# A change to a kernel

A Trainium2 kernel in raw Bass. Each change is traced through the code before it is run; then its result is given, and at the end why.

## The inputs

From the reference program:

~~~python
kernel_name = 'mk_sandwich_d1_jaxref_r8_24f7d8'
_drawn_inputs = setup_inputs
def setup_inputs(seed: int=0):
    np.random.seed(seed)
    _w = jnp.asarray
    def _L0_attn_setup():
        import jax, jax.numpy as jnp
        import numpy as np
        DILATION_RATE = 4
        SEGMENT_SIZE = 64
        key = jax.random.key(seed)
        x = jax.random.normal(key, (4, 1024, 128), dtype=jnp.float32)
        return {'x': x}
    _L0_attn_in = _L0_attn_setup()
    def _L0_ffn_setup():
        import math
        import jax, jax.numpy as jnp
        import numpy as np
        B, T, D, H, E, K, S = (4, 512, 128, 256, 16, 2, 2)
        ROUTE_SCALE = 1.0
        def _swiglu(x, w1, w3, w2):
            return jax.nn.silu(x @ w1) * (x @ w3) @ w2
        key = jax.random.key(seed)
        ks = jax.random.split(key, 9)
        s = 0.02
        return {'x': jax.random.normal(ks[0], (B, T, D), jnp.float32), 'gate_w': jax.random.normal(ks[1], (D, E), jnp.float32) * s, 'gate_b': jnp.zeros((E,), jnp.float32), 'ew1': jax.random.normal(ks[2], (E, D, H), jnp.float32) * s, 'ew3': jax.random.normal(ks[3], (E, D, H), jnp.float32) * s, 'ew2': jax.random.normal(ks[4], (E, H, D), jnp.float32) * s, 'sw1': jax.random.normal(ks[5], (S, D, H), jnp.float32) * s, 'sw3': jax.random.normal(ks[6], (S, D, H), jnp.float32) * s, 'sw2': jax.random.normal(ks[7], (S, H, D), jnp.float32) * s}
    _L0_ffn_in = _L0_ffn_setup()
    _d = {'L0_attn_x': _L0_attn_in['x'], 'L0_ffn_gate_w': _L0_ffn_in['gate_w'], 'L0_ffn_gate_b': _L0_ffn_in['gate_b'], 'L0_ffn_ew1': _L0_ffn_in['ew1'], 'L0_ffn_ew3': _L0_ffn_in['ew3'], 'L0_ffn_ew2': _L0_ffn_in['ew2'], 'L0_ffn_sw1': _L0_ffn_in['sw1'], 'L0_ffn_sw3': _L0_ffn_in['sw3'], 'L0_ffn_sw2': _L0_ffn_in['sw2']}
    _x0 = _d['L0_attn_x']
    _d['L0_attn_x'] = jax.random.normal(jax.random.fold_in(jax.random.key(seed), 1), (4, 512, 128), dtype=_x0.dtype)
    del _x0
    return _d
def setup_inputs(seed=0):
    import zlib
    import numpy as np
    out = dict(_drawn_inputs(seed))
    spreads = {'L0_ffn_gate_b': (0.0, 0.1)}
    factors = {}
    for name, (base, spread) in spreads.items():
        noise = np.random.default_rng([zlib.crc32(name.encode()), seed]).standard_normal(out[name].shape)
        drawn = base * np.exp(spread * noise) if base else spread * noise
        out[name] = jnp.asarray(drawn.astype(out[name].dtype))
    for name, factor in factors.items():
        out[name] = (out[name] * factor).astype(out[name].dtype)
    return out
~~~

## The kernel

This version passes the check below. Parts that the changes do not touch are left out, as marked.

~~~python
from contextlib import ExitStack, nullcontext
import concourse.bass as bass
import numpy as np
from concourse import mybir
B, T, D, E, H, S = 4, 512, 128, 16, 256, 2
N = B * T
NT = N // 128
CAP = 320
CH = 8
CW = N // CH
HB = H // 128
SLOT_ROWS = (128, 128, 64)
HW = 132
EPS = 1e-5
UNASSIGNED = -1.0e38
BITS = (5, 5, 6, 5, 5, 6)
SHIFT = tuple(32 - sum(BITS[:k + 1]) for k in range(len(BITS)))
PAIRS = 2 * NT
HALF_UPS = 32
LATE_UPS = 1
EARLY_UPS = 4
BEFORE_SEARCH = 14
PER_DIGIT = 2
SU = S * HB
IN_SEARCH = BEFORE_SEARCH + PER_DIGIT * (len(BITS) - 1)
ZEROED = 32
AHEAD = 4
LISTS_AHEAD = 4
UNROLLED = 8
ADDED_BY_VECTOR = (2, 3)
IN_SECOND = 4
SCALED = (1, 2)
BY_SCALAR = 2
START = 4
C_ID, C_BLOCK, C_BEFORE, C_DELTA = 0, 128, 256, 384
C_IOTA = 512
C_EIX = C_IOTA + 384
C_PLACE = C_EIX + E
C_SPREAD = C_PLACE + 1
C_SLOT = C_SPREAD + E
C_GBASE = C_SLOT + 4
C_CBASE = C_GBASE + 1
C_ROWS = C_CBASE + 1
C_PAD = C_ROWS + 128
C_STEP = C_PAD + HW
C_ALL = C_STEP + CW
def constants():
    c = np.zeros((128, C_ALL), np.float32)
    p = np.arange(128)
    c[:, C_ID:C_ID + 128] = np.eye(128)
    same = p[:, None] // CH == p[None, :] // CH
    c[:, C_BLOCK:C_BLOCK + 128] = same
    c[:, C_BEFORE:C_BEFORE + 128] = same & (p[:, None] < p[None, :])
    c[:, C_DELTA:C_DELTA + 128] = np.eye(128) - np.eye(128, k=1)
    c[:, C_IOTA:C_IOTA + 384] = np.arange(384)
    c[:, C_EIX:C_EIX + E] = np.arange(E)
    c[:, C_PLACE] = p // CH + 1
    c[:, C_SPREAD:C_SPREAD + E] = p[:, None] == CH * np.arange(E)
    for k in range(3):
        c[:, C_SLOT + k] = p + 128 * k
    c[:, C_SLOT + 3] = p + CAP - 128
    c[:, C_GBASE] = CAP * (p // CH)
    c[:, C_CBASE] = NT // CH * (p % CH)
    c[:E, C_ROWS:C_ROWS + 128] = p[None, :] // CH == np.arange(E)[:, None]
    c[:, C_PAD + D] = -1.0
    m = np.arange(CW)
    row = NT * (64 * (m % 2) + m // 4) + m // 2 % 2
    c[:, C_STEP:C_STEP + CW] = np.diff(np.append(row, N - NT // CH * (CH - 1)))
    return c
def build(nc, x, gate_w, gate_b, ew1, ew3, ew2, sw1, sw3, sw2, consts, out):
    f32, bf16, f16, i32 = mybir.dt.float32, mybir.dt.bfloat16, mybir.dt.float16, mybir.dt.int32
    ALU, ACT, AX = mybir.AluOpType, mybir.ActivationFunctionType, mybir.AxisListType.X
    v, s_, g_ = nc.vector, nc.scalar, nc.gpsimd
    ctx = ExitStack()
    with ctx:
        def sb(name, shape, dt=f32):
            return ctx.enter_context(nc.sbuf_tensor(name, shape, dt))
        def sem(name):
            return ctx.enter_context(nc.semaphore(name))
        htab = nc.dram_tensor("htab", [N + 1, HW], f32).ap()
        ytab = nc.dram_tensor("ytab", [2 * N, D], f32).ap()
        def tiled(ap):
            v = ap.rearrange("(a q rp r2) d -> r2 rp q a d", q=64, rp=2, r2=2)
            return [[v[r2][rp] for rp in range(2)] for r2 in range(2)]
        def tiles(buf):
            v = buf[:, :, :].rearrange("p (a rp) d -> p rp a d", rp=2)
            return [[v[64 * r2:64 * r2 + 64, rp] for rp in range(2)] for r2 in range(2)]
        cst = sb("cst", [128, C_ALL])
        steps_of_rows = cst[:, C_STEP:C_STEP + CW]
        def by_partition(table, first, tiles_):
            return table[first:first + N, :].rearrange("(p t) d -> p t d", t=NT)[:, tiles_]
        xs_in = sb("x_in", [128, NT, D])
        xn = sb("xn", [128, NT, D + 2])
        y = sb("y", [128, 2 * NT, D])
        xnT, P = y[:, 0:NT, :], y[:, NT:2 * NT, :]
        x1 = sb("x1", [128, NT, D])
        h = sb("h", [128, NT, HW])
        hT = sb("hT", [128, NT * 128])
        ones = sb("ones", [128, 2])
        zeros = sb("zeros", [128, 512])
        idle = sb("idle", [128, 512], bf16)
        bn = [sb(f"bn{k}", [128, NT, 6]) for k in range(4)]
        mv = [sb(f"mv{k}", [128, NT, 2]) for k in range(4)]
        var = [sb(f"var{k}", [128, NT]) for k in range(4)]
        rstd = [sb(f"rstd{k}", [128, NT]) for k in range(4)]
        nmean = [sb(f"nmean{k}", [128, NT]) for k in range(4)]
        shift = [sb(f"shift{k}", [128, NT]) for k in range(4)]
        lsum = sb("lsum", [128, NT])
        lsq = sb("lsq", [128, NT])
        half = sb("half", [128, 4])
        lg = sb("lg", [128, NT, E])
        mx = sb("mx", [128, NT])
        ex = sb("ex", [128, NT, E])
        sc = sb("sc", [128, NT, E])
        inv = sb("inv", [128, NT])
        top = sb("top", [128, NT, 8])
        pick = sb("pick", [128, NT, 8], mybir.dt.uint32)
        ohp = sb("ohp", [128, PAIRS, E], bf16)
        prod = sb("prod", [128, PAIRS, E])
        kv = sb("kv", [128, PAIRS])
        flip = sb("flip", [128, PAIRS], i32)
        code = sb("code", [128, PAIRS], i32)
        digit_i = sb("digit_i", [128, len(BITS), PAIRS], i32)
        digit = sb("digit", [128, len(BITS), PAIRS, 2], bf16)
        chosen = sb("chosen", [128, PAIRS, 2], bf16)
        digit_of = sb("digit_of", [128, E], bf16)
# ... lines 127 to 144 left out
        gw = sb("gw", [128, E])
        wmP = sb("wmP", [128, 2, E, CH])
        onesb = sb("onesb", [128, 128], bf16)
        beforef = cst[:, C_BEFORE:C_BEFORE + 128]
# ... lines 149 to 159 left out
        K = sb("K", [128, CW])
# ... lines 161 to 170 left out
        R = sb("R", [128, CW + 1], f16)
# ... lines 172 to 193 left out
        total = xn[:, :, 0:D]
        res = xs_in
        bank = [ctx.enter_context(nc.psum_tensor(f"bank{i}", [128, 512], f32)) for i in range(8)]
        P_BANK, BASE_BANK = (4, 4, 7), 7
        G_BANK, U_BANK = (1, 2), (3, 5)
        UP_BANK = [3, 5, 6, 7, 0, 1, 2, 4] + [(3, 5, 0, 1)[u % 4] for u in range(HALF_UPS - 8 - LATE_UPS)] + [6] * LATE_UPS
        GATE_PARTS, GATE_BANK = ((0, 3), (3, 4)), (2, 4)
        SUM_BANK = (4, 0, 7, 1)
        def group(b, last=False):
            return slice(8 * (b // 2) + b % 2, 8 * (b // 2) + 8, 2) if last else slice(4 * b, 4 * b + 4)
        def group_tiles(b, last=False):
            return range(NT)[group(b, last)]
        def attended_pair(t):
            return bank[4 + (t // 2) % 4][:, 0:2 * (D + 2)].rearrange("p (t d) -> p t d", t=2)
        def attended(t):
            return attended_pair(t)[:, t % 2, :]
        def of_slot(ap, j):
            return ap[:, bass.ds(j, 1)]
        def load_x(eng, r2):
            for half_ in range(2):
                a = CH // 2 * half_
                for rp in range(2):
                    eng.dma_start(tiles(xs_in)[r2][rp][:, a:a + CH // 2], tiled(x)[r2][rp][:, a:a + CH // 2]).then_inc(s_x[half_], 16)
        s_id, s_const, s_w, s_bias = sem("identity_loaded"), sem("constants_loaded"), sem("weights_loaded"), sem("bias_loaded")
        s_x = [sem("x_first_half_loaded"), sem("x_second_half_loaded")]
        s_zero, s_pad, s_hw = sem("zeros_set"), sem("pad_row_written"), sem("htab_written")
        s_half, s_set = sem("half_set"), sem("fills_set")
        s_var = [sem(f"var{k}_ready") for k in range(4)]
        s_r = [sem(f"rstd{k}_ready") for k in range(4)]
        s_sh1, s_idle, s_xnv = sem("attn_shift_ready"), sem("idle_set"), sem("xn_by_vector_ready")
        s_hv, s_scaled = sem("last_h_ready"), sem("attention_scaled")
        s_last = sem("last_tiles_ready")
        s_fin4 = sem("last_result_ready")
        s_xn, s_xt, s_xtc = sem("xn_ready"), sem("x_transposed"), sem("xT_copied")
        s_sc, s_ex, s_pv, s_x1 = sem("scores_ready"), sem("probs_ready"), sem("attn_ready"), sem("x1_ready")
        s_h, s_ht, s_htc, s_lg = sem("h_ready"), sem("h_transposed"), sem("hT_copied"), sem("logits_ready")
        s_lmx, s_gex = sem("logits_centred"), sem("gate_exp_ready")
        s_h1 = sem("choices_in_h")
        s_nct = sem("expert_counts_ready")
        s_lval, s_spread, s_list = sem("list_values_ready"), sem("list_spread"), sem("list_ready")
        s_wm, s_kt = sem("masked_logits_ready"), sem("expert_major_ready")
        s_reach, s_cnt, s_found = sem("levels_reached"), sem("counts_ready"), sem("digit_found")
        s_bc, s_same, s_thr = sem("digit_broadcast"), sem("matches_ready"), sem("threshold_rows_ready")
        s_tables, s_lgc, s_asg = sem("small_tables_ready"), sem("logits_copied"), sem("assignments_ready")
        s_bcc, s_tok0, s_tkf = sem("digit_copied"), sem("first_tokens_of_slots"), sem("slot_positions")
        s_xg, s_kv, s_K = sem("gathered_rows_cleared"), sem("chosen_logits_ready"), sem("expert_major_copied")
        s_up, s_sil, s_gu, s_w2m = sem("shared_up_done"), sem("shared_silu_done"), sem("shared_gu_done"), sem("mean_w2_ready")
        s_eq, s_eqt, s_R, s_D, s_Dc = (sem("ties_counted"), sem("tie_totals"), sem("rows_ready"), sem("differences_ready"),
                                       sem("differences_copied"))
        s_ge, s_G, s_tok = sem("slots_compared"), sem("prefix_rows_ready"), sem("tokens_of_slots")
        s_wl = [sem(f"expert_weights{k}_loaded") for k in range(AHEAD)]
        s_gat = [sem(f"rows{k}_gathered") for k in range(AHEAD)]
        s_sct = [sem(f"rows{k}_scattered") for k in range(AHEAD)]
        s_dst = sem("destinations_ready")
        s_lone = sem("last_third_tile_scattered")
        s_gt, s_gtc = sem("gathered_transposed"), sem("gathered_T_copied")
        s_eu, s_es, s_eg, s_ed, s_yc = (sem("expert_up_done"), sem("expert_silu_done"), sem("expert_gu_done"),
# ... lines 251 to 255 left out
        s_n4, s_fin, s_out = sem("result_normed"), sem("result_ready"), sem("out_written")
        s_v, s_dv = sem("vector_step"), sem("vector_end_step")
        counts_from_start = (s_gt, s_dst, s_yc, s_y1, s_gtc, s_eg, s_ed, s_tok, s_tok0, s_tkf, s_G)
        def repeated(eng, n, body):
            def from_(i, k):
                with eng.If(i + k < n):
                    body(i + k, k % AHEAD)
                    if k + 1 < UNROLLED:
                        from_(i, k + 1)
            with eng.Fori(0, E - UNROLLED + 1, UNROLLED) as i:
                from_(i, 0)
        def only(eng, n, j):
            return eng.If(n > j) if j > 1 else nullcontext()
        def places(eng, n, body):
            def from_(j):
                with eng.If(n > j):
                    body(j, j % AHEAD)
                    if j + 1 < E:
                        from_(j + 1)
            body(0, 0), body(1, 1)
            from_(2)
        def columns(k):
            first = 3 * k - k % 2
            return slice(first, first + 3)
        def full_columns(k):
            return slice(3 * k, 3 * k + 2)
        def paired_column(k):
            return 3 * (k - k % 2) + 2
        def place_of(m, k):
            return 3 * k + m if m < 2 else paired_column(k)
        def own_rows(m, k):
            return slice(0, SLOT_ROWS[m]) if m < 2 or not k % 2 else slice(128 - SLOT_ROWS[m], 128)
        def slots(m, k):
            return slice(128 * m, 128 * m + 128) if m < 2 or not k % 2 else slice(CAP - 128, CAP)
        def gathered(j, k):
            return loaded(j, k) if not k % 2 else 32 // AHEAD * (j - k) + 32
        def loaded(j, k):
            return 48 // AHEAD * (j - k) + 48
        def scattered(eng, n):
            eng.wait_ge(s_lone, 16)
            for k in range(AHEAD):
                eng.wait_ge(s_sct[k], (48 if k % 2 else 32) * ((n + AHEAD - 1 - k) // AHEAD) + ZEROED)
        def load_results(eng, choice):
            for half_ in range(2):
                at = slice(8 * half_, 8 * half_ + 8)
                eng.dma_start(y[:, NT * choice + at.start:NT * choice + at.stop, :],
                              by_partition(ytab, N * choice, at)).then_inc(s_yl[half_], 16)
        def store(eng, g, r2):
            eng.wait_ge(s_fin, g + 1) if g < B - 1 else eng.wait_ge(s_fin4, 1)
            a = group(g, True).start // 2
            eng.dma_start(tiled(out)[r2][g % 2][:, a:a + 4], tiles(res)[r2][g % 2][:, a:a + 4]).then_inc(s_out, 16)
        def in_use(eng):
            return eng.value_load(elist_i[0:1, E:E + 1], min_val=2, max_val=E)
        block = ctx.enter_context(nc.Block())
# ... lines 310 to 328 left out
            def load_weights(j, k):
                e = sp.value_load(elist_i[0:1, bass.ds(j, 1)], min_val=0, max_val=E - 1)
                sp.wait_ge(s_ed, j + 1 - AHEAD + START)
                sp.dma_start(w1e[:, k], ew1[bass.ds(e, 1)].rearrange("o d h -> d (o h)")).then_inc(s_wl[k], 16)
                sp.dma_start(w3e[:, k], ew3[bass.ds(e, 1)].rearrange("o d h -> d (o h)")).then_inc(s_wl[k], 16)
                sp.dma_start(w2e[:, k], ew2[bass.ds(e, 1)].rearrange("o (k p) d -> p (o k) d", p=128)).then_inc(s_wl[k], 16)
# ... lines 335 to 342 left out
        def _(pool):
# ... lines 344 to 348 left out
            def normalise(k, b, shifted):
                q = group(b, k == 3)
                seen = (3 if k == 3 else 2) * b
                pool.wait_ge(s_var[k], b + 1)
                g_.tensor_tensor(rstd[k][:, q], var[k][:, q], half[:], ALU.pow).then_inc(s_r[k], 1)
                if shifted:
                    pool.wait_ge(s_r[k], seen + 1)
                    g_.tensor_tensor(shift[k][:, q], nmean[k][:, q], rstd[k][:, q], ALU.mult).then_inc(s_r[k], 1)
            for b in range(B):
                normalise(0, b, b < BY_SCALAR)
# ... lines 359 to 363 left out
            pool.wait_ge(s_r[1], B)
            g_.tensor_tensor(shift[1][:], mv[1][:, :, 0], rstd[1][:], ALU.mult).then_inc(s_sh1, 1)
            pool.wait_ge(s_const, 16)
            g_.tensor_copy(levels[:], cst[:, C_IOTA + 2:C_IOTA + 66])
# ... lines 368 to 390 left out
            def gather_rows(rows_at, place, counted):
                g_.indirect_dma_start(
                    out=xg[:, place, :], out_offset=None, in_=htab[:, :],
                    in_offset=bass.IndirectOffsetOnAxis(ap=rows_at, axis=0),
                    bounds_check=last_token, oob_is_err=False).then_inc(s_gat[counted], 16)
            def gather(j, k):
                pool.wait_ge(s_gt, j + 1 - AHEAD + START)
                pool.wait_ge(s_dst, j + 1 - AHEAD + START)
                pool.wait_ge(s_hw, 64)
                for m in range(2):
                    pool.wait_ge((s_tok0, s_tok)[m], j + 1 + START)
                    gather_rows(tok[:, 3 * j + m:3 * j + m + 1], 3 * k + m, k)
            def gather_pair(j, k):
                if j == 0:
                    pool.wait_ge(s_tok, 2 + START)
                else:
                    with pool.If(n > j + 1):
                        pool.wait_ge(s_tok, j + 2 + START)
                pool.wait_ge(s_gt, j + 2 - AHEAD + START)
                pool.wait_ge(s_dst, j + 2 - AHEAD + START)
                pool.wait_ge(s_hw, 64)
                gather_rows(tok[:, 3 * j + 2:3 * j + 3], 3 * k + 2, k)
            def scatter_rows(rows, place, signal):
                g_.indirect_dma_start(
                    out=ytab[:, :], out_offset=bass.IndirectOffsetOnAxis(ap=dst[0:rows, place:place + 1], axis=0),
                    in_=ye[0:rows, place, :], in_offset=None,
                    bounds_check=last_result, oob_is_err=False).then_inc(signal, 16)
# ... lines 418 to 440 left out
            def scatter_and_gather(j, k):
                scatter(j, k)
                if j + AHEAD + 1 < E:
                    with only(pool, n, j + AHEAD + 1):
                        gather(j + AHEAD + 1, (k + 1) % AHEAD)
                        if k % 2:
                            gather_pair(j + AHEAD + 1, (k + 1) % AHEAD)
# ... lines 448 to 455 left out
        def _(ac):
            load_x(ac, 1)
            ac.dma_start(cst[:, 0:128], consts[:, 0:128]).then_inc(s_id, 16)
            def norm(k, t, dst_, src):
                return s_.activation(dst_, src, ACT.Identity, bias=shift[k][:, t:t + 1], scale=rstd[k][:, t:t + 1])
            def norm_x(b):
                ac.wait_ge(s_r[0], 2 * b + 2)
                for t in range(4 * b, 4 * b + 4):
                    last = norm(0, t, xn[:, t, 0:D], xs_in[:, t, :])
                last.then_inc(s_xn, 1)
            def copy_xT(b):
                ac.wait_ge(s_xt, b + 1)
                s_.activation(xnT[:, 4 * b:4 * b + 4, :], bank[b % 2][:, :], ACT.Identity).then_inc(s_xtc, 1)
            def exponentials(b):
                ac.wait_ge(s_sc, b + 1)
                ac.wait_ge(s_set, 1)
                sc4 = bank[2 + b % 2][:, :].rearrange("p (t k) -> p t k", t=4)
                for r2 in range(2):
                    q = slice(64 * r2, 64 * r2 + 64)
                    s_.activation(P[q, 4 * b:4 * b + 4, q], sc4[q, :, q], ACT.Exp, scale=float(D) ** -0.5).then_inc(s_ex, 1)
            def norm_h(b):
                ac.wait_ge(s_r[2], 2 * b + 2)
                for t in range(4 * b, 4 * b + 4):
                    last = norm(2, t, h[:, t, 0:D], x1[:, t, :])
                last.then_inc(s_h, 1)
            def copy_hT(b):
                ac.wait_ge(s_ht, b + 1)
                s_.activation(hT[:, 512 * b:512 * b + 512], bank[b % 2][:, :], ACT.Identity).then_inc(s_htc, 1)
            norm_x(0), norm_x(1), copy_xT(0), copy_xT(1), exponentials(0), exponentials(1), copy_xT(2)
            copy_xT(3), exponentials(2), exponentials(3)
            def gate_exponentials(part_):
                ac.wait_ge(s_lmx, part_ + 1)
                q = slice(4 * GATE_PARTS[part_][0], 4 * GATE_PARTS[part_][1])
                s_.activation(ex[:, q, :], sc[:, q, :], ACT.Exp).then_inc(s_gex, 1)
            ac.wait_ge(s_w, 64)
            s_.activation(w2m[:], w2s[:], ACT.Identity, scale=1.0 / S).then_inc(s_w2m, 1)
            def scale_attended(b):
                ac.wait_ge(s_r[1], b + 1)
                for t in group_tiles(b):
                    ins = s_.activation(x1[:, t, :], attended(t)[:, 0:D], ACT.Identity, scale=rstd[1][:, t:t + 1])
                    if t % 2:
                        ins.then_inc(s_scaled, 1)
            scale_attended(1), norm_h(0), scale_attended(2), copy_hT(0), norm_h(1), copy_hT(1)
            norm_h(2), copy_hT(2), copy_hT(B - 1)
            gate_exponentials(0)
            gate_exponentials(1)
            s_.preload_act_table(ACT.Silu)
            def activate_up(u):
                at, half_ = u // 2, slice(256 * (u % 2), 256 * (u % 2) + 256)
                ac.wait_ge(s_up, u + 1)
                s_.activation(gu[:, at, half_], bank[UP_BANK[u]][:, 0:256], ACT.Silu)
                s_.activation(upc[:, at, half_], bank[UP_BANK[u]][:, 256:512], ACT.Identity).then_inc(s_sil, 1)
            for u in range(HALF_UPS):
                activate_up(u)
                if u == BEFORE_SEARCH + 4 * PER_DIGIT - 1:
                    ac.wait_ge(s_kt, 1)
                    s_.activation(K[:, :].rearrange("p (q rp r2) -> p rp r2 q", rp=2, r2=2),
                                  bank[4][:, 0:CW].rearrange("p (rp r2 q) -> p rp r2 q", rp=2, r2=2), ACT.Identity).then_inc(s_K, 1)
            n = in_use(ac)
            def copy_gathered(j, k):
                ac.wait_ge(s_gt, j + 1 + START)
                s_.activation(xgT[:, k % 2], bank[0][:, 0:CAP], ACT.Identity).then_inc(s_gtc, 1)
            def hidden(j, k):
                for hb in range(HB):
                    ac.wait_ge(s_eu, 2 * j + hb + 1)
                    s_.activation(sile[:, hb], bank[G_BANK[hb]][:, 0:CAP], ACT.Silu).then_inc(s_es, 1)
            def weigh(j, k):
                ac.wait_ge(s_ed, j + 1 + START)
                ac.wait_ge(s_dst, j + 1 + START)
                for m in range(3):
                    own, place = own_rows(m, k), place_of(m, k)
                    at = place - columns(k).start
                    last = s_.activation(ye[own, place], bank[6][own, 128 * m:128 * m + 128], ACT.Identity,
                                         scale=wslot[own, k, at:at + 1])
                    if m == 0:
                        last.then_inc(s_y1, 1)
                last.then_inc(s_yc, 1)
            copy_gathered(0, 0)
            def expert(j, k):
                hidden(j, k)
                if j + 1 < E:
                    with only(ac, n, j + 1):
                        copy_gathered(j + 1, (k + 1) % AHEAD)
                weigh(j, k)
            places(ac, n, expert)
            scattered(ac, n)
            load_results(ac, 1)
            for b in range(B - 1):
                ac.wait_ge(s_r[3], 3 * b + 3)
                for i, t in enumerate(group_tiles(b, True)):
                    last = norm(3, t, total[:, t, :], bank[SUM_BANK[b]][:, 128 * i:128 * i + 128])
                last.then_inc(s_n4, 1)
            ac.wait_ge(s_r[3], 3 * B)
            for i, t in enumerate(group_tiles(B - 1, True)):
                ac.wait_ge(s_last, i + 1)
                last = s_.activation(res[:, t, :], total[:, t, :], ACT.Identity, bias=shift[3][:, t:t + 1])
            last.then_inc(s_fin4, 1)
            store(ac, B - 1, 1)
        @block.vector
        def _(dv):
            done = [0]
            def link(ins):
                done[0] += 1
                ins.then_inc(s_v, 1)
                dv.wait_ge(s_v, done[0])
            def mark(ins):
                done[0] += 1
                ins.then_inc(s_v, 1)
                return done[0]
            ended = [0]
            def end_link(ins):
                ended[0] += 1
                ins.then_inc(s_dv, 1)
                dv.wait_ge(s_dv, ended[0])
            def stats(k, b, src):
                for i, t in enumerate(group_tiles(b, k == 3)):
                    last = v.bn_stats(bn[k][:, t, :], src(i, t))
                wait = end_link if k == 3 else link
                wait(last)
                for t in group_tiles(b, k == 3):
                    last = v.bn_aggr(mv[k][:, t, :], bn[k][:, t, :])
                wait(last)
                q = group(b, k == 3)
                if k != 1:
                    v.tensor_scalar(nmean[k][:, q], mv[k][:, q, 0], -1.0, None, ALU.mult)
                    v.tensor_scalar(var[k][:, q], mv[k][:, q, 1], EPS, None, ALU.add).then_inc(s_var[k], 1)
            def over_tiles(ap, nt):
                return ap.rearrange("p (o e) -> p o e", o=1).broadcast_to([128, nt, E])
            v.memset(idle[:], 0.0).then_inc(s_idle, 1)
            for b in range(B):
                dv.wait_ge(s_x[b // 2], 64)
                stats(0, b, lambda i, t: xs_in[:, t, :])
            for b in range(BY_SCALAR, B):
                dv.wait_ge(s_r[0], BY_SCALAR + b + 1)
                for t in group_tiles(b):
                    last = v.tensor_scalar(xn[:, t, 0:D], xs_in[:, t, :], mv[0][:, t, 0:1], rstd[0][:, t:t + 1],
                                           ALU.subtract, ALU.mult)
                last.then_inc(s_xnv, 1)
            def residual_stream(b, half_):
                if b in SCALED:
                    q = slice(4 * b + 2 * half_, 4 * b + 2 * half_ + 2)
                    dv.wait_ge(s_scaled, 2 * (b - SCALED[0]) + half_ + 1)
                    return v.tensor_tensor(x1[:, q, :], x1[:, q, :], xs_in[:, q, :], ALU.add)
                for t in group_tiles(b)[2 * half_:2 * half_ + 2]:
                    last = v.scalar_tensor_tensor(x1[:, t, :], attended(t)[:, 0:D], rstd[1][:, t:t + 1], xs_in[:, t, :],
                                                  ALU.mult, ALU.add)
                return last
            for b in range(B + 1):
                if b < B:
                    q = group(b)
                    dv.wait_ge(s_pv, b + 1)
                    for t in (4 * b, 4 * b + 2):
                        last = v.tensor_copy(lsum[:, t:t + 2], attended_pair(t)[:, :, D])
                    copied = mark(last)
                    for t in group_tiles(b):
                        last = v.bn_stats(bn[1][:, t, :], attended(t)[:, 0:D])
                    counted = mark(last)
                    dv.wait_ge(s_v, copied)
                    v.scalar_tensor_tensor(lsq[:, q], lsum[:, q], EPS * 16, lsum[:, q], ALU.mult, ALU.mult)
                if b:
                    dv.wait_ge(s_r[1], b)
                    residual_stream(b - 1, 0)
                if b < B:
                    dv.wait_ge(s_v, counted)
                    for t in group_tiles(b):
                        last = v.bn_aggr(mv[1][:, t, :], bn[1][:, t, :])
                    averaged = mark(last)
                if b:
                    residual_stream(b - 1, 1).then_inc(s_x1, 1)
                if b < B:
                    dv.wait_ge(s_v, averaged)
                    v.tensor_tensor(var[1][:, q], lsq[:, q], mv[1][:, q, 1], ALU.add).then_inc(s_var[1], 1)
                if b:
                    dv.wait_ge(s_x1, b)
                    stats(2, b - 1, lambda i, t: x1[:, t, :])
            dv.wait_ge(s_r[2], 2 * B - 1)
            for t in group_tiles(B - 1):
                last = v.tensor_scalar(h[:, t, 0:D], x1[:, t, :], mv[2][:, t, 0:1], rstd[2][:, t:t + 1],
                                       ALU.subtract, ALU.mult)
            last.then_inc(s_hv, 1)
            dv.wait_ge(s_bias, 16)
            wrote = {}
            def part_of(part_):
                b0, b1 = GATE_PARTS[part_]
                q = slice(4 * b0, 4 * b1)
                nt = 4 * (b1 - b0)
                return q, bank[GATE_BANK[part_]][:, 0:E * nt].rearrange("p (t e) -> p t e", e=E), \
                    lambda ap: ap[:, q].rearrange("p (t o) -> p t o", o=1).broadcast_to([128, nt, E])
            def largest(part_):
                q, logits, over_experts = part_of(part_)
                dv.wait_ge(s_lg, GATE_PARTS[part_][1])
                wrote["largest", part_] = mark(v.tensor_reduce(mx[:, q], logits, AX, ALU.max))
            def centred(part_):
                q, logits, over_experts = part_of(part_)
                dv.wait_ge(s_v, wrote["largest", part_])
                v.tensor_tensor(sc[:, q, :], logits, over_experts(mx), ALU.subtract).then_inc(s_lmx, 1)
                v.tensor_copy(lg[:, q, :], logits).then_inc(s_lgc, 1)
            def summed(part_):
                q, logits, over_experts = part_of(part_)
                dv.wait_ge(s_gex, part_ + 1)
                wrote["summed", part_] = mark(v.tensor_reduce(mx[:, q], ex[:, q, :], AX, ALU.add))
            def inverted(part_):
                q, logits, over_experts = part_of(part_)
                dv.wait_ge(s_v, wrote["summed", part_])
                wrote["inverted", part_] = mark(v.reciprocal(inv[:, q], mx[:, q]))
            def divided(part_):
                q, logits, over_experts = part_of(part_)
                dv.wait_ge(s_v, wrote["inverted", part_])
                wrote["divided", part_] = mark(v.tensor_tensor(sc[:, q, :], ex[:, q, :], over_experts(inv), ALU.mult))
            def biased(part_):
                q, logits, over_experts = part_of(part_)
                dv.wait_ge(s_v, wrote["divided", part_])
                wrote["biased", part_] = mark(v.tensor_tensor(sc[:, q, :], sc[:, q, :],
                                                              over_tiles(bias[:], len(range(NT)[q])), ALU.add))
            def best(part_):
                dv.wait_ge(s_v, wrote["biased", part_])
                for t in range(NT)[part_of(part_)[0]]:
                    last = v.max(top[:, t, :], sc[:, t, :])
                wrote["best", part_] = mark(last)
            def picked(part_, tiles_):
                dv.wait_ge(s_v, wrote["best", part_])
                for t in tiles_:
                    last = v.max_index(pick[:, t, :], top[:, t, :], sc[:, t, :])
                return last
# ... lines 680 to 698 left out
            def extract(ks):
                for k in ks:
                    last = v.tensor_scalar(digit_i[:, k], code[:], SHIFT[k], (1 << BITS[k]) - 1, ALU.logical_shift_right,
                                           ALU.bitwise_and)
                link(last)
                q = slice(ks[0], ks[-1] + 1)
                twice = digit_i[:, q, :].rearrange("p k (n o) -> p (k n) o", o=1).broadcast_to([128, PAIRS * len(ks), 2])
                link(v.tensor_scalar(digit[:, q].rearrange("p k n o -> p (k n) o"), twice, 1.0, None, ALU.add))
            def reach(k):
                n_levels = 1 << BITS[k]
                of_pair = digit[:, k].rearrange("p n (j o) -> p n j o", j=1).broadcast_to([128, PAIRS, n_levels // 2, 2])
                level = levels[:, 0:n_levels].rearrange("p (n j o) -> p n j o", n=1, o=2).broadcast_to(
                    [128, PAIRS, n_levels // 2, 2])
                v.tensor_tensor(reached[:, k % 2, 0:PAIRS * n_levels].rearrange("p (n j o) -> p n j o", n=PAIRS, o=2),
                                of_pair, level, ALU.is_ge).then_inc(s_reach, 1)
            def mask(k):
                of_pair = digit[:, k].rearrange("p n (j o) -> p n j o", j=1).broadcast_to([128, PAIRS, E // 2, 2])
                before = ohp if k == 0 else same
                link(v.tensor_tensor(masked[:, :, :].rearrange("p n (j o) -> p n j o", o=2),
                                     before[:, :, :].rearrange("p n (j o) -> p n j o", o=2), of_pair, ALU.mult))
            def counts(k):
                return bank[6][0:E, 0:1 << BITS[k]]
            def find(k):
                dv.wait_ge(s_cnt, k + 1)
                v.tensor_scalar(junk_d[:, 0, 0:1 << BITS[k]], counts(k), room[:, 0:1] if k else float(CAP), None,
                                ALU.is_ge, ALU.add, accum_out=found[:, k:k + 1]).then_inc(s_found, 1)
            def leave(k):
                dv.wait_ge(s_found, k + 1)
                link(v.scalar_tensor_tensor(junk_d[:, 1, 0:1 << BITS[k]], cst[0:E, C_IOTA:C_IOTA + (1 << BITS[k])],
                                            found[:, k:k + 1], counts(k), ALU.is_equal, ALU.mult, accum_out=past[:, 0:1]))
                if k:
                    link(v.tensor_tensor(room[:], room[:], past[:], ALU.subtract))
                else:
                    link(v.tensor_scalar(room[:], past[:], -1.0, float(CAP), ALU.mult, ALU.add))
            def match(k):
                dv.wait_ge(s_bc, k + 1)
                v.tensor_scalar(digit_of[:], bank[7][:, 0:E], 1.0, None, ALU.add).then_inc(s_bcc, 1)
                dv.wait_ge(s_bcc, k + 1)
                for c in range(2):
                    q = slice(NT * c, NT * c + NT)
                    v.tensor_tensor(same[:, q, :], masked[:, q, :], over_tiles(digit_of[:], NT), ALU.is_equal).then_inc(s_same, 1)
                dv.wait_ge(s_same, 2 * k + 2)
# ... lines 741 to 761 left out
            link(v.scalar_tensor_tensor(at_place[:], rank[:], cst[:, C_PLACE:C_PLACE + 1], used[:], ALU.is_equal,
                                        ALU.mult, accum_out=lval[:, 0:1]))
            v.tensor_scalar(lspread[:], cst[:, C_SPREAD:C_SPREAD + E], lval[:, 0:1], None, ALU.mult).then_inc(s_lval, 1)
            find(4), leave(4), match(4), mask(5)
            dv.wait_ge(s_thr, 1)
# ... lines 767 to 778 left out
            v.tensor_scalar(above[:], K[:], least, None, ALU.is_gt, ALU.add, accum_out=tot[:, 0:1])
            v.tensor_scalar(ties[:], K[:], least, None, ALU.is_equal, ALU.add, accum_out=tot[:, 1:2]).then_inc(s_eq, 1)
            dv.wait_ge(s_eq, 1)
            one = ones[:, 0:1].broadcast_to([128, CW])
# ... lines 783 to 795 left out
            def compare(j, k):
                dv.wait_ge(s_G, j - 1 + START)
                v.tensor_scalar(ge[:, k % 2], cst[:, C_IOTA:C_IOTA + 384], of_slot(e320, j), gstart[:, 0:1],
                                ALU.add, ALU.is_ge).then_inc(s_ge, 1)
            def positions(j, m, k):
                at = 256 * (m % 2)
                slot = C_SLOT + (3 if m == 2 and k % 2 else m)
                v.scalar_tensor_tensor(junk[:, m], bank[P_BANK[m]][:, at:at + CW], cst[:, slot:slot + 1],
                                       steps_of_rows, ALU.is_le, ALU.mult,
                                       accum_out=tokf[:, bass.ds(3 * j + m, 1)]).then_inc(s_tkf, 1)
            def indices(j, m, count_):
                dv.wait_ge(s_tkf, 3 * j + m + count_ + START)
                return v.tensor_tensor(tok[:, bass.ds(3 * j + m, count_)], tokf[:, bass.ds(3 * j + m, count_)],
                                       bank[BASE_BANK][:, 256 + m:256 + m + count_], ALU.add)
# ... lines 810 to 837 left out
            def product(at):
                v.tensor_tensor(gu[:, at, :], gu[:, at, :], upc[:, at, :], ALU.mult).then_inc(s_gu, 1)
            def expert(j, k):
                if j + LISTS_AHEAD < E:
# ... lines 842 to 845 left out
                v.tensor_scalar(ne1[:, k], xg[:, mine, D], of_slot(elist, j), None, ALU.not_equal)
                v.tensor_tensor(wdiff[:, k], xg[:, mine, D + 2], xg[:, mine, D + 1], ALU.subtract).then_inc(s_v, 3)
                dv.wait_ge(s_v, steps + 6 * j + 3)
                v.tensor_tensor(wdiff[:, k], wdiff[:, k], ne1[:, k], ALU.mult).then_inc(s_v, 3)
                dv.wait_ge(s_v, steps + 6 * j + 6)
                dv.wait_ge(s_yc, j + 1 - AHEAD + START)
                v.tensor_tensor(wslot[:, k], wdiff[:, k], xg[:, mine, D + 1], ALU.add)
                if k % 2 == 0:
                    dv.wait_ge(s_sct[k], 32 // AHEAD * (j - k) + ZEROED)
                    dv.wait_ge(s_sct[k + 1], 48 // AHEAD * (j - k) + ZEROED)
                else:
                    dv.wait_ge(s_sct[k], 48 // AHEAD * (j - k) + ZEROED)
                dv.wait_ge(s_tok, j + 1 + START)
                full, paired, own = full_columns(k), paired_column(k), own_rows(2, k)
                first = k % 2
                v.scalar_tensor_tensor(dst[:, full], ne1[:, k, first:first + 2], float(N), tok[:, bass.ds(3 * j, 2)],
                                       ALU.mult, ALU.add)
                third = paired - columns(k).start
                v.scalar_tensor_tensor(dst[own, paired:paired + 1], ne1[own, k, third:third + 1], float(N),
                                       tok[own, bass.ds(3 * j + paired - 3 * k, 1)], ALU.mult, ALU.add).then_inc(s_dst, 1)
                for hb in range(HB):
                    dv.wait_ge(s_es, 2 * j + hb + 1)
                    v.tensor_tensor(gue[:, hb], sile[:, hb], bank[U_BANK[hb]][:, 0:CAP], ALU.mult).then_inc(s_eg, 1)
                if j == 1:
                    for at in range(IN_SECOND):
# ... lines 871 to 877 left out
            def end_stats(b):
                dv.wait_ge(s_sum, b + 1)
                stats(3, b, lambda i, t: bank[SUM_BANK[b]][:, 128 * i:128 * i + 128])
            def residual(b):
                q = group(b, True)
                dv.wait_ge(s_n4, b + 1)
                v.tensor_tensor(res[:, q, :], total[:, q, :], x1[:, q, :], ALU.add).then_inc(s_fin, 1)
# ... lines 885 to 889 left out
            residual(0)
            end_stats(2), end_stats(3), residual(1)
            dv.wait_ge(s_r[3], 3 * B - 2)
            for i, t in enumerate(group_tiles(B - 1, True)):
                v.scalar_tensor_tensor(total[:, t, :], bank[SUM_BANK[B - 1]][:, 128 * i:128 * i + 128],
                                       rstd[3][:, t:t + 1], x1[:, t, :], ALU.mult, ALU.add).then_inc(s_last, 1)
            residual(2)
        @block.tensor
        def _(pe):
            t_ = nc.tensor
            def keep_clock(bank_, times):
                for _i in range(times):
                    t_.matmul(bank[bank_][:], idle[:, 0:128], idle[:], start=True, stop=True)
            def transpose_x(b):
                pe.wait_ge(s_xn, b + 1) if b < BY_SCALAR else pe.wait_ge(s_xnv, b + 1 - BY_SCALAR)
                if b == 0:
                    pe.wait_ge(s_id, 16)
                else:
                    pe.wait_ge(s_xtc, max(b - 1, 1)) if b >= 2 else None
                for t in range(4):
                    last = t_.transpose(bank[b % 2][:, 128 * t:128 * t + 128], xn[:, 4 * b + t, 0:D], ident)
                last.then_inc(s_xt, 1)
            def scores(b):
                pe.wait_ge(s_xtc, b + 1)
                if b >= 2:
                    pe.wait_ge(s_ex, 2 * (b - 1))
                for t in range(4):
                    xt = xnT[:, 4 * b + t, :]
                    last = t_.matmul(bank[2 + b % 2][:, 128 * t:128 * t + 128], xt, xt, start=True, stop=True)
                last.then_inc(s_sc, 1)
            def attend(b):
                pe.wait_ge(s_ex, 2 * (b + 1))
                if b >= 2:
                    pe.wait_ge(s_x1, b - 1)
                for t in range(4 * b, 4 * b + 4):
                    last = t_.matmul(attended(t), P[:, t, :], xn[:, t, :], start=True, stop=True)
                last.then_inc(s_pv, 1)
            def transpose_h(b):
                pe.wait_ge(s_h, b + 1) if b < B - 1 else pe.wait_ge(s_hv, 1)
                pe.wait_ge(s_htc, b - 1) if b >= 2 else pe.wait_ge(s_xtc, b + 3)
                for t in range(4):
                    last = t_.transpose(bank[b % 2][:, 128 * t:128 * t + 128], h[:, 4 * b + t, 0:D], ident)
                last.then_inc(s_ht, 1)
            def gate(b):
                pe.wait_ge(s_htc, b + 1)
                part_ = b // 3
                for t in range(4 * b, 4 * b + 4):
                    at = E * (t - 4 * GATE_PARTS[part_][0])
                    last = t_.matmul(bank[GATE_BANK[part_]][:, at:at + E], hT[:, 128 * t:128 * t + 128], gw[:],
                                     start=True, stop=True)
                last.then_inc(s_lg, 1)
            pe.wait_ge(s_idle, 1)
            with pe.Fori(0, 8):
                keep_clock(7, 4)
            transpose_x(0), transpose_x(1), scores(0), scores(1), attend(0), transpose_x(2)
            attend(1), transpose_x(3), scores(2), scores(3)
            keep_clock(0, 4)
            attend(2)
            keep_clock(0, 14)
            attend(3)
            keep_clock(3, 4)
            pe.wait_ge(s_w, 64)
            def up_gate(u):
                c, k, at = u // (2 * SU), u // 2 % SU, 512 * (u // (2 * SU)) + 256 * (u % 2)
                used_by = [w for w in range(u) if UP_BANK[w] == UP_BANK[u]]
                if used_by:
                    pe.wait_ge(s_sil, used_by[-1] + 1)
                elif UP_BANK[u] in GATE_BANK:
                    pe.wait_ge(s_lgc, GATE_BANK.index(UP_BANK[u]) + 1)
                elif UP_BANK[u] in (5, 6, 7):
                    pe.wait_ge(s_x1, 3 if UP_BANK[u] == 5 else 4)
                t_.matmul(bank[UP_BANK[u]][:, 0:256], w1s[:, k // HB, 128 * (k % HB):128 * (k % HB) + 128],
                          hT[:, at:at + 256], start=True, stop=True)
            def up_linear(u):
                k, at = u // 2 % SU, 512 * (u // (2 * SU)) + 256 * (u % 2)
                t_.matmul(bank[UP_BANK[u]][:, 256:512], w3s[:, k // HB, 128 * (k % HB):128 * (k % HB) + 128],
                          hT[:, at:at + 256], start=True, stop=True).then_inc(s_up, 1)
            def ups(first, end):
                for u in range(first, end):
                    up_gate(u), up_linear(u)
            def count(k):
                n_levels = 1 << BITS[k]
                pe.wait_ge(s_reach, k + 1)
                for c in range(2):
                    if k:
                        pe.wait_ge(s_same, 2 * k - 1 + c)
                    for p in range(NT * c, NT * c + NT):
                        last = t_.matmul(bank[6][0:E, 0:n_levels], (same if k else ohp)[:, p, :],
                                         reached[:, k % 2, n_levels * p:n_levels * p + n_levels],
                                         start=p == 0, stop=p == PAIRS - 1)
                last.then_inc(s_cnt, 1)
            def broadcast(k):
                pe.wait_ge(s_found, k + 1)
                t_.matmul(bank[7][:, 0:E], found[:, k:k + 1].broadcast_to([E, 128]), id16[:], start=True,
                          stop=True).then_inc(s_bc, 1)
            def threshold(half_):
                pe.wait_ge(s_found, 3 * half_ + 3)
                for m in range(3):
                    last = t_.matmul(bank[2][:, 300 + half_:301 + half_], rows_of[:, m],
                                     found[:, 3 * half_ + m:3 * half_ + m + 1], start=m == 0, stop=m == 2)
                last.then_inc(s_thr, 1)
            def down(t, k):
                g, i = 2 * (t // 8) + t % 2, t // 2 % 4
                t_.matmul(bank[SUM_BANK[g]][:, 128 * i:128 * i + 128],
                          gu[:, SU * (t // 4) + k, 128 * (t % 4):128 * (t % 4) + 128],
                          w2m[:, k, :], start=i == 0 and k == 0, stop=False)
# ... lines 996 to 1015 left out
            def beside(k):
                first = BEFORE_SEARCH + PER_DIGIT * k
                up_gate(first), broadcast(k)
                if k == 4:
                    threshold(0)
                up_linear(first), ups(first + 1, first + PER_DIGIT)
# ... lines 1022 to 1051 left out
            def prefixes(j, k):
                pe.wait_ge(s_ge, j + 1)
                pe.wait_ge(s_tok, j + START)
                for m in range(3):
                    at = 256 * (m % 2)
                    t_.matmul(bank[P_BANK[m]][:, at:at + CW], ge[:, k % 2, slots(m, k)], Dl[:, 0:CW], start=True, stop=True)
                    last = t_.matmul(bank[BASE_BANK][:, 256 + m:257 + m], ge[:, k % 2, slots(m, k)], Dl[:, CW:CW + 1],
                                     start=True, stop=True)
                last.then_inc(s_G, 1)
# ... lines 1061 to 1070 left out
            def transpose_gathered(j, k):
                pe.wait_ge(s_gat[k], gathered(j, k))
                pe.wait_ge(s_gtc, j + START)
                for m, rows in enumerate(SLOT_ROWS):
                    own = own_rows(m, k)
                    last = t_.transpose(bank[0][:, 128 * m:128 * m + rows], xg[own, place_of(m, k), 0:D], ident[own, own])
                last.then_inc(s_gt, 1)
            def expert_up(j, k):
                pe.wait_ge(s_wl[k], loaded(j, k))
                pe.wait_ge(s_gtc, j + 1 + START)
                pe.wait_ge(s_eg, 2 * j + START)
                for hb in range(HB):
                    t_.matmul(bank[G_BANK[hb]][:, 0:CAP], w1e[:, k, 128 * hb:128 * hb + 128], xgT[:, k % 2], start=True, stop=True)
                    t_.matmul(bank[U_BANK[hb]][:, 0:CAP], w3e[:, k, 128 * hb:128 * hb + 128], xgT[:, k % 2],
                              start=True, stop=True).then_inc(s_eu, 1)
# ... lines 1086 to 1097 left out
            def expert(j, k):
                expert_up(j, k)
                with pe.If(j + LISTS_AHEAD < n):
                    prefixes(j + LISTS_AHEAD, k + LISTS_AHEAD)
                with pe.If(j + 1 < n):
                    transpose_gathered(j + 1, (k + 1) % AHEAD)
                expert_down(j, k)
# ... lines 1105 to 1107 left out
            def downs(c):
                for k in range(SU):
                    pe.wait_ge(s_gu, SU * c + k + 1)
                    for t in range(4 * c, 4 * c + 4):
                        down(t, k)
# ... lines 1113 to 1127 left out
_INS = ["L0_attn_x", "L0_ffn_gate_w", "L0_ffn_gate_b", "L0_ffn_ew1", "L0_ffn_ew3", "L0_ffn_ew2",
        "L0_ffn_sw1", "L0_ffn_sw3", "L0_ffn_sw2"]
def kernel(**inputs):
# ... lines 1131 to 1136 left out
    for name in _INS:
# ... lines 1138 to 1141 left out
        args.append(nc.dram_tensor(f"in_{name}", a.shape, _mybir.dt.from_np(a.dtype), kind="ExternalInput").ap())
    arrays["in_constants"] = constants()
    args.append(nc.dram_tensor("in_constants", (128, C_ALL), _mybir.dt.float32, kind="ExternalInput").ap())
    args.append(nc.dram_tensor("out_0", (N, D), _mybir.dt.float32, kind="ExternalOutput").ap())
# ... lines 1146 to 1149 left out
~~~

## The check

Each version is built for the chip and then run in the instruction-level simulator with its race detector on. The run must end, and the outputs must be finite and agree with the reference within bounds. A version can fail by a data race, a semaphore race, a deadlock, NaN or inf, wrong values, a read of memory that it has not written, or a refusal by the build. The simulator fills memory that was never written with NaN and refuses most reads of bytes that still belong to an earlier tile.

## Change 1, to the kernel above

~~~diff
--- before.py
+++ after.py
@@ -30,7 +30,7 @@
 ADDED_BY_VECTOR = (2, 3)
 IN_SECOND = 4
 SCALED = (1, 2)
-BY_SCALAR = 2
+BY_SCALAR = 1
 START = 4
 C_ID, C_BLOCK, C_BEFORE, C_DELTA = 0, 128, 256, 384
 C_IOTA = 512
@@ -105,7 +105,6 @@
         rstd = [sb(f"rstd{k}", [128, NT]) for k in range(4)]
         nmean = [sb(f"nmean{k}", [128, NT]) for k in range(4)]
         shift = [sb(f"shift{k}", [128, NT]) for k in range(4)]
-        lsum = sb("lsum", [128, NT])
         lsq = sb("lsq", [128, NT])
         half = sb("half", [128, 4])
         lg = sb("lg", [128, NT, E])
@@ -210,12 +209,11 @@
         def of_slot(ap, j):
             return ap[:, bass.ds(j, 1)]
         def load_x(eng, r2):
-            for half_ in range(2):
-                a = CH // 2 * half_
+            for part_, (a, end) in enumerate(((0, 2), (2, 4), (4, 8))):
                 for rp in range(2):
-                    eng.dma_start(tiles(xs_in)[r2][rp][:, a:a + CH // 2], tiled(x)[r2][rp][:, a:a + CH // 2]).then_inc(s_x[half_], 16)
+                    eng.dma_start(tiles(xs_in)[r2][rp][:, a:end], tiled(x)[r2][rp][:, a:end]).then_inc(s_x[part_], 16)
         s_id, s_const, s_w, s_bias = sem("identity_loaded"), sem("constants_loaded"), sem("weights_loaded"), sem("bias_loaded")
-        s_x = [sem("x_first_half_loaded"), sem("x_second_half_loaded")]
+        s_x = [sem("x_first_group_loaded"), sem("x_second_group_loaded"), sem("x_last_groups_loaded")]
         s_zero, s_pad, s_hw = sem("zeros_set"), sem("pad_row_written"), sem("htab_written")
         s_half, s_set = sem("half_set"), sem("fills_set")
         s_var = [sem(f"var{k}_ready") for k in range(4)]
@@ -229,6 +227,7 @@
         s_h, s_ht, s_htc, s_lg = sem("h_ready"), sem("h_transposed"), sem("hT_copied"), sem("logits_ready")
         s_lmx, s_gex = sem("logits_centred"), sem("gate_exp_ready")
         s_h1 = sem("choices_in_h")
+        s_sq = sem("attention_sums_squared")
         s_nct = sem("expert_counts_ready")
         s_lval, s_spread, s_list = sem("list_values_ready"), sem("list_spread"), sem("list_ready")
         s_wm, s_kt = sem("masked_logits_ready"), sem("expert_major_ready")
@@ -481,8 +480,13 @@
             def copy_hT(b):
                 ac.wait_ge(s_ht, b + 1)
                 s_.activation(hT[:, 512 * b:512 * b + 512], bank[b % 2][:, :], ACT.Identity).then_inc(s_htc, 1)
-            norm_x(0), norm_x(1), copy_xT(0), copy_xT(1), exponentials(0), exponentials(1), copy_xT(2)
-            copy_xT(3), exponentials(2), exponentials(3)
+            def square_sums(b):
+                ac.wait_ge(s_pv, b + 1)
+                for t in (4 * b, 4 * b + 2):
+                    last = s_.activation(lsq[:, t:t + 2], attended_pair(t)[:, :, D], ACT.Square, scale=(EPS * 16) ** 0.5)
+                last.then_inc(s_sq, 1)
+            norm_x(0), copy_xT(0), exponentials(0), copy_xT(1), exponentials(1), copy_xT(2)
+            square_sums(0), copy_xT(3), square_sums(1), exponentials(2), exponentials(3)
             def gate_exponentials(part_):
                 ac.wait_ge(s_lmx, part_ + 1)
                 q = slice(4 * GATE_PARTS[part_][0], 4 * GATE_PARTS[part_][1])
@@ -495,7 +499,7 @@
                     ins = s_.activation(x1[:, t, :], attended(t)[:, 0:D], ACT.Identity, scale=rstd[1][:, t:t + 1])
                     if t % 2:
                         ins.then_inc(s_scaled, 1)
-            scale_attended(1), norm_h(0), scale_attended(2), copy_hT(0), norm_h(1), copy_hT(1)
+            scale_attended(1), square_sums(2), norm_h(0), scale_attended(2), square_sums(3), copy_hT(0), norm_h(1), copy_hT(1)
             norm_h(2), copy_hT(2), copy_hT(B - 1)
             gate_exponentials(0)
             gate_exponentials(1)
@@ -583,7 +587,7 @@
                 return ap.rearrange("p (o e) -> p o e", o=1).broadcast_to([128, nt, E])
             v.memset(idle[:], 0.0).then_inc(s_idle, 1)
             for b in range(B):
-                dv.wait_ge(s_x[b // 2], 64)
+                dv.wait_ge(s_x[min(b, 2)], 64)
                 stats(0, b, lambda i, t: xs_in[:, t, :])
             for b in range(BY_SCALAR, B):
                 dv.wait_ge(s_r[0], BY_SCALAR + b + 1)
@@ -604,14 +608,9 @@
                 if b < B:
                     q = group(b)
                     dv.wait_ge(s_pv, b + 1)
-                    for t in (4 * b, 4 * b + 2):
-                        last = v.tensor_copy(lsum[:, t:t + 2], attended_pair(t)[:, :, D])
-                    copied = mark(last)
                     for t in group_tiles(b):
                         last = v.bn_stats(bn[1][:, t, :], attended(t)[:, 0:D])
                     counted = mark(last)
-                    dv.wait_ge(s_v, copied)
-                    v.scalar_tensor_tensor(lsq[:, q], lsum[:, q], EPS * 16, lsum[:, q], ALU.mult, ALU.mult)
                 if b:
                     dv.wait_ge(s_r[1], b)
                     residual_stream(b - 1, 0)
@@ -624,6 +623,7 @@
                     residual_stream(b - 1, 1).then_inc(s_x1, 1)
                 if b < B:
                     dv.wait_ge(s_v, averaged)
+                    dv.wait_ge(s_sq, b + 1)
                     v.tensor_tensor(var[1][:, q], lsq[:, q], mv[1][:, q, 1], ALU.add).then_inc(s_var[1], 1)
                 if b:
                     dv.wait_ge(s_x1, b)
@@ -905,7 +905,7 @@
                 if b == 0:
                     pe.wait_ge(s_id, 16)
                 else:
-                    pe.wait_ge(s_xtc, max(b - 1, 1)) if b >= 2 else None
+                    pe.wait_ge(s_xtc, b - 1) if b >= 2 else None
                 for t in range(4):
                     last = t_.transpose(bank[b % 2][:, 128 * t:128 * t + 128], xn[:, 4 * b + t, 0:D], ident)
                 last.then_inc(s_xt, 1)
@@ -941,7 +941,7 @@
             pe.wait_ge(s_idle, 1)
             with pe.Fori(0, 8):
                 keep_clock(7, 4)
-            transpose_x(0), transpose_x(1), scores(0), scores(1), attend(0), transpose_x(2)
+            transpose_x(0), scores(0), transpose_x(1), attend(0), scores(1), transpose_x(2)
             attend(1), transpose_x(3), scores(2), scores(3)
             keep_clock(0, 4)
             attend(2)
~~~

### Trace

1. The hunks, in order.
 - `BY_SCALAR` goes from 2 to 1. It governs Pool `normalise(0, ...)`, the Vector `xn` loop and the `transpose_x` waits.
 - `lsum` is removed, which frees 64 bytes per partition.
 - `load_x` sends three parts, and `s_x` has three semaphores.
 - `s_sq` is new.
 - On ACT, `square_sums` is new. It reads column D of banks 4 to 7 and writes `lsq`. The order of the first ACT calls changes.
 - On Vector, x is awaited through `s_x[min(b, 2)]`, the `lsum` copy and `lsq` product go together with the `copied` wait, and `dv.wait_ge(s_sq, b + 1)` comes in.
 - On PE, the `s_xtc` threshold in `transpose_x` loses its `max`, and the first calls are reordered.

2. Does each `s_x` wait cover its rows? A tile is t = 2a + rp, so group b holds a = 2b and 2b+1. Part 0 has a = 0,1 (group 0), part 1 has a = 2,3 (group 1), and part 2 has a = 4..7 (groups 2 and 3). `min(b, 2)` gives 0, 1, 2, 2. Each part has two rp copies from each of two r2 calls: 4 × 16 = 64, the awaited value. No partial count is used, as the Trainium skill's DMA page requires. Source and destination slices both use `a:end`, with equal shapes.

3. Do the `s_r[0]` counts still fit? Pool adds 2 for b=0 (rstd, then shift after its wait for 0+1) and 1 each for b=1, 2, 3, so the totals are 2, 3, 4, 5. ACT `norm_x(0)` waits for 2. Vector waits for `BY_SCALAR + b + 1`: 3, 4, 5 for b=1, 2, 3. Every wait matches the rstd just made. `shift[0]` of group 1 is no longer written. Its printed reader, `norm_x(1)`, is gone too, and Vector uses `mv[0]`, linked in `stats`, and `rstd[0]`.

4. `transpose_x`: b=0 waits for `s_xn` 1, and b=1, 2, 3 wait for `s_xnv` 1, 2, 3, one increment per Vector group. Bank reuse: b=2 overwrites bank 0 after `s_xtc` ≥ 1, so after `copy_xT(0)`. b=3 overwrites bank 1 after `s_xtc` ≥ 2, so after `copy_xT(1)`. The old `max(b - 1, 1)` equals `b - 1` for both, so nothing is weakened.

5. Can the new orders lock?
 - PE: tx0, scores0 (xtc 1), tx1 (xnv 1), attend0 (ex 2), scores1 (xtc 2), tx2, attend1 (ex 4), tx3, scores2 (xtc 3, ex 2), scores3 (xtc 4, ex 4), attend2 (ex 6, x1 1), attend3 (ex 8, x1 2).
 - ACT: norm0, copy0 (xt 1), exp0 (sc 1), copy1 (xt 2), exp1 (sc 2), copy2 (xt 3), sq0 (pv 1), copy3 (xt 4), sq1 (pv 2), exp2, exp3.
 - exp0 frees attend0. copy1 frees scores1, which frees exp1, and that frees attend1. tx2 precedes attend1 on PE, and tx3 follows it without needing any later ACT step, so copy3 gets xt 4. sq1 needs only attend1. There is no cycle up to here.

6. The later part. Vector b=0 waits for sq 1 and then signals var. Vector b=1 needs pv 2 and r1 1, makes x1 reach 1, and waits for sq 2. ACT `scale_attended(1)` needs r1 2, which comes after that. Vector b=2 takes pv 3, waits for scaled 1 and 2, and raises `s_x1` to 2 before waiting for sq 3. ACT `square_sums(2)` follows `scale_attended(1)` and needs pv 3, for which attend2 needs ex 6 and x1 1. `norm_h(0)` needs the group 0 statistics of x1, which Vector issues at the end of its b=1 trip, before b=2. `scale_attended(2)` needs r1 3, hence sq 3, already issued. `square_sums(3)` needs pv 4, and attend3 needs x1 2, raised before the sq 3 wait. Vector b=3 then waits for sq 4, issued before `copy_hT(0)`. This closes too.

7. Who writes `lsq` before its read? `square_sums(b)` covers t = 4b,4b+1 and 4b+2,4b+3, the whole of `group(b)`. The increment rides on the second activation, and ACT is strict FIFO. Vector waits for `s_sq` b+1 immediately before the add. The value is (sqrt(16·EPS)·sum)² = 16·EPS·sum², equal to the removed product apart from rounding. The call takes fp32 PSUM to fp32 SBUF with an immediate scale, which is legal on ACT. The bank view is [128,2] with a step of D+2, the one the removed copy used.

8. Is a bank overwritten while ACT still reads column D? Group 0 lies in banks 4,5, which attend2 rewrites after `s_x1` ≥ 1. Vector raises that in its b=1 trip, after waiting for sq 1 in b=0. Group 1 (banks 6,7) and attend3: `s_x1` ≥ 2 follows the sq 2 wait. For later users, ups in bank 5 wait for x1 3 (after sq 3), and banks 6 and 7 wait for x1 4 (after sq 4). Gate part 1 writes bank 4 after `s_htc` 4, later than all of these. So the removed Vector copy's protection is carried by `s_sq` and then `s_x1`.

9. Do two readers meet in one bank? After `s_pv` b+1, `square_sums(b)` on ACT and `v.bn_stats(..., attended(t)[:, 0:D])` on Vector both read banks 4,5 or 6,7 on all partitions, and nothing orders them. The bytes are disjoint (column D against 0:D) and neither is a write. The Trainium skill's PSUM page says that ScalarE and VectorE reads of one bank and quadrant in the same cycle raise `PSUM_COLLISION` on silicon, reads against reads included. This is a real hardware hazard. No stored value can depend on the order of two reads, so a detector built on conflicting accesses has no read/write pair here. One that models banks would flag it. The printed lines do not settle which kind the simulator has, so this risk stays open.

10. Does `xn` feed attend in time? attend(b) reads `xn` group b, including the fill columns. `exponentials` waits for `s_set` before `s_ex`, and transpose_x(b) has already waited for the group's data on the same PE queue, in the new order as well: tx1 before attend1, tx2 before attend2. Scores use banks 2,3: scores2 after ex 2 and scores3 after ex 4, so both previous exponentials are done. `keep_clock(0, 4)` follows scores3, which needs `s_xtc` 4, so copy_xT(2) has left bank 0.

11. Resources and left-out lines. Two more semaphores are small against the 256 on the core, of which some are reserved, and SBUF shrinks. The Pool lines between the first and second normalisation are left out, but their printed counterparts' counts for k = 1 and 2 do not depend on `BY_SCALAR`. `Square` is named among ScalarE's functions and has the tightest error budget.

12. Weighing. Counts, order, coverage and values all close. The riskiest new access is ACT's read of column D. Its overwrite hazard is closed by `dv.wait_ge(s_sq, b + 1)` before the next `s_x1`. What stays open is the read-against-read bank overlap of step 9. The forecast is a pass, with a bank conflict as the main alternative.

Verdict before the run: it passes the check (chance of passing: 70 in 100).

### Result

The version failed with a data race.

~~~text
PsumBankConflict: PSUM bank conflict (core 0): Activation READ(bank4) and the earlier DVE READ(bank4) both use PSUM bank 4, partitions 0-31, and nothing orders them: the earlier instruction is DVE instruction #55 and engine Activation is only synchronized with DVE instructions through #49.
Prior Instruction I-1694 : DVE BNStats out=[dt.float32@bn1_set+6:[[96, 128], [1, 6]]] in=[dt.float32@bank4_set+130:[[512, 128], [1, 128]]] 
Current Instruction I-1103 : ACT Activation wait:S[attn_ready]>=1 out=[dt.float32@lsq_set:[[16, 128], [1, 2]]] in=[dt.float32@bank4_set+128:[[512, 128], [130, 2]], 0, 0.012649110640673518, 0] func=ActivationFunctionType.Square 
~~~

## Trying a fix

Step 9 found this. The message's Activation READ is `square_sums(0)`, released by `attn_ready` 1; the DVE READ, #55, is a `v.bn_stats` of group 0, beyond the #49 known to Activation. Moving the `s_sq` wait before `bn_stats` orders every group's pair.

~~~diff
--- before.py
+++ after.py
@@ -609,4 +609,5 @@
                     q = group(b)
                     dv.wait_ge(s_pv, b + 1)
+                    dv.wait_ge(s_sq, b + 1)
                     for t in group_tiles(b):
                         last = v.bn_stats(bn[1][:, t, :], attended(t)[:, 0:D])
@@ -624,5 +625,4 @@
                 if b < B:
                     dv.wait_ge(s_v, averaged)
-                    dv.wait_ge(s_sq, b + 1)
                     v.tensor_tensor(var[1][:, q], lsq[:, q], mv[1][:, q, 1], ALU.add).then_inc(s_var[1], 1)
                 if b:
~~~

ACT's two column reads now end before Vector opens the same banks, for all four groups, and `lsq` stays covered. The earlier wait could lock, but `square_sums(2)` needs only `s_r[1]` 2 and `s_x1` 1, and `square_sums(3)` needs `s_r[1]` 3 and `s_x1` 2, all supplied by earlier Vector trips. No count or space changes. A fault hidden behind this one, perhaps in a left-out line, remains the main risk. Chance of passing: 88 in 100.

The patched version passed the check.

The run confirms that the moved wait closes the reported pair and locks nothing; the patched version was not run on a chip. It cures the fault and keeps `square_sums`. It gives up Vector's overlap of `bn_stats` with those reads. ACT could instead wait for `bn_stats`. "needs only `s_r[1]` 2 and `s_x1` 1" is false: `attend(2)` also waits for `s_ex` 6. The list for `square_sums(3)` is short too: `attend(3)` waits for `s_ex` 8, and `norm_h(0)`, ahead of it on ACT, waits for `s_r[2]` 2. Nor do Vector trips supply everything: ACT raises `s_ex`, and Pool raises `s_r[1]` and `s_r[2]` after Vector's `s_var`. Pool's calls for k = 1 and 2 are not among the printed lines, so that part of the argument against a lock rests on left-out lines and on the run.

## Why change 1 failed

The message and the Trainium skill's PSUM page give one rule: two engines may not use one bank and quadrant unordered, reads included. Before the change, the `lsum` copy and `bn_stats` shared Vector's in-order queue.

A chip would be harmed if the two streams overlap: the page measured `PSUM_COLLISION` for read against read, with wrong data in colliding reads. This kernel on a chip: not run.

The trace in hindsight. Step 9 found the exact pair and the skill page's rule, then left it open: "The printed lines do not settle which kind the simulator has". The rule and the missing order were both in hand before the run and should have carried the forecast. Step 9's ground for doubt, "No stored value can depend on the order of two reads", does not make the pair harmless: the same page measured wrong data in colliding reads, and `lsq` and `bn` store what those reads return. Step 12 then ranked this unordered pair below a pass and said that "Counts, order, coverage and values all close", though step 9 had left an order open. It named the right access as the riskiest, ACT's read of column D, but answered only its overwrite hazard, which step 8 had already closed.

Step 8's "removed Vector copy's protection is carried by `s_sq`" holds against later PE writes, not against `bn_stats` of the same trip. The old copy was also protected from `bn_stats` by sharing its engine, and that was lost. Step 6 shows only that the waits cannot lock.

To carry over. When a PSUM access is added or moves to another engine, list every other engine's access to that bank × quadrant between the shared producer's signal and the next ordering wait. An unordered pair on two engines is a fault even if both only read disjoint columns.
